# A change to a kernel

A Trainium2 kernel in raw Bass. Each change is traced through the code before it is run; then its result is given, and at the end why.

## The inputs

The reference program's inputs, by name, type and shape:

~~~text
L0_attn_a_x: float32 [2, 1024, 256]
L0_attn_a_wq: float32 [256, 256]
L0_attn_a_wk: float32 [256, 64]
L0_attn_a_wv: float32 [256, 64]
L0_attn_a_wo: float32 [256, 256]
L0_attn_b_Wq: float32 [256, 256]
L0_attn_b_bq: float32 [256]
L0_attn_b_Wk: float32 [256, 256]
L0_attn_b_bk: float32 [256]
L0_attn_b_Wv: float32 [256, 256]
L0_attn_b_bv: float32 [256]
L0_attn_b_Wo: float32 [256, 256]
L0_attn_b_bo: float32 [256]
L0_ffn_w_gate_up: float32 [2048, 256]
L0_ffn_w_down: float32 [256, 1024]
~~~

## The kernel

This version passes the check below. Parts that the changes do not touch are left out, as marked.

~~~python
from collections import namedtuple
from contextlib import ExitStack
import concourse.bass as bass
from concourse import mybir
F32 = mybir.dt.float32
F32R = mybir.dt.float32r
BF16 = mybir.dt.bfloat16
ALU = mybir.AluOpType
ACT = mybir.ActivationFunctionType
AX_X = mybir.AxisListType.X
ds = bass.ds
P = 128
BATCH, SEQ, DIM = 2, 1024, 256
TILES = BATCH * SEQ // P
KC = DIM // P
CHUNK = 4
CHUNKS = TILES // CHUNK
NT = CHUNK * P
# ... lines 19 to 23 left out
PARTS = 3
QB = SEQ // P
# ... lines 26 to 30 left out
MROW = 96
# ... lines 32 to 38 left out
    a.heads, a.kv, a.bias = heads, kv_heads, bias
# ... lines 40 to 43 left out
    a.nqk = (heads + kv_heads) * d
    a.nv = kv_heads * d
    a.row = PARTS * d
    a.blocks = -(-(heads + kv_heads) * a.row // P)
    a.batches = 1 if a.blocks <= 8 else 2
# ... lines 49 to 69 left out
UNITS = max_units()
# ... lines 71 to 79 left out
def wait(eng, sem, value):
    if not isinstance(value, int) or value > 0:
        eng.wait_ge(sem, value)
def past(eng, sem, count):
    eng.wait_ge(sem, count + 1)
def open_counts(eng, *counts):
    for sem in counts:
        eng.nop().then_inc(sem, 1)
def hybrid_layer(nc, x_in, wq_a, wk_a, wv_a, wo_a, wq_b, bq_b, wk_b, bk_b, wv_b, bv_b, wo_b, bo_b,
                 w_gate_up, w_down, rope, out):
    A = attention_shapes(32, 8, False)
    B = attention_shapes(16, 16, True)
# ... lines 92 to 96 left out
    with ExitStack() as ctx:
        def sb(name, shape, dt=F32):
            return ctx.enter_context(nc.sbuf_tensor(name, shape, dt))
# ... lines 100 to 102 left out
        PS = ctx.enter_context(nc.psum_tensor("PS", [P, 8, NT], F32))
        PSB = PS[:, :, :].bitcast(BF16)
# ... lines 105 to 115 left out
        w_gu = w_ffn[:, 0:2 * KC * INTER].rearrange("p (k n) -> p k n", k=KC)
        w_dn = w_ffn[:, 2 * KC * INTER:].rearrange("p (m n) -> p m n", m=MC)
        bias_qkv = sb("bias_qkv", [P, 3 * DIM])
        bias_out = sb("bias_out", [P, DIM])
        rope_sb = sb("rope_sb", [P, QB, 2 * A.d])
        ident = sb("ident", [P, P])
        ident_b = sb("ident_b", [P, P], BF16)
        mask_b = sb("mask_b", [P, P], BF16)
        v_st = sb("v_st", [P, QB, HG, 32])
        mx = sb("mx", [P, 2, QB, HG])
        neg_rest = sb("neg_rest", [P, QB, HG])
        neg_m = sb("neg_m", [P, PARTS, HG, QB], BF16)
        mT = sb("mT", [PARTS * HG * QB, P], BF16)
        o_sb = sb("o_sb", [P, NT])
        rden = sb("rden", [P, 4, HG, 1])
        raw_b = sb("raw_b", [P, 4, KC, DIM])
# ... lines 132 to 137 stand in the diff
            def att_sb(name, shape, dt=F32):
                return attention_ctx.enter_context(nc.sbuf_tensor(name, shape, dt))
            QT = att_sb("QT", [P, 3, HG * SEQ], BF16)
            KT = att_sb("KT", [P, 3, HG * SEQ], BF16)
            v_all = att_sb("v_all", [P, TILES, DIM])
            attn_mem = att_sb("attn_mem", [P, TILES * DIM])
            work = att_sb("work", [P, 3 * HG * NT])
        attn = attn_mem[:, :].rearrange("p (t n) -> p t n", t=TILES)
        parts_T = attn_mem[:, 0:B.blocks * NT // 2].bitcast(BF16).rearrange("p (b t) -> p b t", b=B.blocks)
        PT = work[:, :].rearrange("p (s h q) -> p s h q", s=3, h=HG)
        raw_gu = work[:, 0:16 * DIM].rearrange("p (o n) -> p o n", o=16)
        raw_dn = work[:, 16 * DIM:16 * DIM + 2 * INTER].rearrange("p (o n) -> p o n", o=2)
        w_split = [sb("w_high", [P, 3 * KC * INTER], F32R), sb("w_low", [P, 3 * KC * INTER], F32R)]
        xnT_split = [sb("xnT_high", [P, KC, NT], F32R), sb("xnT_low", [P, KC, NT], F32R)]
        h_split = [sb("h_high", [P, MC, NT], F32R), sb("h_low", [P, MC, NT], F32R)]
        gate_sb = sb("gate_sb", [P, 2, NT])
        h_sb = sb("h_sb", [P, 2, NT])
        w_gu_split = [w[:, 0:2 * KC * INTER].rearrange("p (k n) -> p k n", k=KC) for w in w_split]
        w_dn_split = [w[:, 2 * KC * INTER:3 * KC * INTER].rearrange("p (m n) -> p m n", m=MC) for w in w_split]
        WEIGHT_BANKS_OF = [[raw_gu[:, o + i, k * P:(k + 1) * P] for i in range(4)]
                           for k in range(KC) for o in range(0, 2 * INTER // P, 4)]
        WEIGHT_BANKS_TO = [w_gu[:, k, o * P:(o + 4) * P] for k in range(KC) for o in range(0, 2 * INTER // P, 4)]
        WEIGHT_BANKS_OF += [[raw_dn[:, o, (m + i) * P:(m + i + 1) * P] for i in range(2) for o in range(KC)]
                            for m in range(0, MC, 2)]
        WEIGHT_BANKS_TO += [w_dn[:, m:m + 2, :].rearrange("p m n -> p (m n)") for m in range(0, MC, 2)]
# ... lines 163 to 171 stand in the diff
        ATT = {L: sems(f"att_{L}", att_names) for L in "ab"}
        WO = {L: sems(f"wo_{L}", "split_high split_low at_ready t_ready atT_ready y_ready bias_added x_added") for L in "ab"}
        FFN = [sems(f"ffn{n}", "xn_ready xt_ready x_high x_low gu_ready silu_done h_ready h_high h_low y_ready x_added")
               for n in range(2)]
        s_out = sems("out", "stored")
        block = ctx.enter_context(nc.Block())
        @block.sync
        def _(sp):
            for c in range(CHUNKS):
                wait(sp, s_in.x, 16 * c)
                sp.dma_start(x[:, c * CHUNK:(c + 1) * CHUNK, :],
# ... lines 183 to 193 stand in the diff
                    wait(sp, s.st_ready, 2 * STEPS * (g - 2))
                    wait(sp, s.loaded, 16 * L.loads * g)
                    q_src = scratch[ds(j * (HG * L.row), HG * L.row), ds(seq * SEQ, SEQ)]
                    q_src = q_src.rearrange("(h r) t -> r h t", h=HG)
                    k_src = scratch[ds(j * (L.kh * L.row) + L.heads * L.row, L.kh * L.row), ds(seq * SEQ, SEQ)]
                    k_src = k_src.rearrange("(h r) t -> r h t", h=L.kh)
                    for part, n, row in L.q_runs:
                        dst = QT[row:row + n * L.d, ds(g % 3, 1), :].rearrange("p x (h t) -> p (x h) t", h=HG)
                        sp.dma_start(dst, q_src[part * L.d:(part + n) * L.d, :, :]).then_inc(s.loaded, 16)
                    for part, n, row in L.k_runs:
                        for r in range(n):
                            dst = KT[row + r * L.d:row + (r + 1) * L.d, ds(g % 3, 1), 0:L.kh * SEQ]
                            sp.dma_start(dst.rearrange("p x (h t) -> p (x h) t", h=L.kh),
                                         k_src[part * L.d:(part + 1) * L.d, :, :]).then_inc(s.loaded, 16)
                def load_max(g):
                    sp.wait_ge(s.mT_copied, g + 1)
                    sp.dma_start(scratch_m, mT[:, :]).then_inc(s.m_stored, 16)
                    sp.wait_ge(s.m_stored, g * 16 + 16)
                    sp.dma_start(QT[MROW:MROW + PARTS, ds(g % 3, 1), :].rearrange("p x n -> p (x n)"),
                                 scratch_m.rearrange("(r x) t -> r (x t)", r=PARTS)).then_inc(s.m_loaded, 16)
                def group(g, second=True):
# ... lines 215 to 221 stand in the diff
                load(0)
                load(1)
                load_max(0)
                group(0)
                with sp.Fori(1, L.groups - 2) as g:
                    group(g)
# ... lines 228 to 232 left out
            with sp.Fori(0, CHUNKS) as c:
                past(sp, FFN[1].x_added, c * CHUNK + CHUNK)
                sp.dma_start(out_rows[:, ds(c * CHUNK, CHUNK), :], x[:, ds(c * CHUNK, CHUNK), :])\
                    .then_inc(s_out.stored, 16)
            sp.wait_ge(s_out.stored, 16 * CHUNKS)
        @block.gpsimd
        def _(pool):
            nc.gpsimd.memset(ident[:, :], 1.0).then_inc(s_in.zero, 1)
# ... lines 241 to 247 left out
            nc.gpsimd.tensor_copy(ident_b[:, :], ident[:, :]).then_inc(s_in.const, 1)
# ... lines 249 to 252 left out
            nc.gpsimd.memset(KT[MROW:MROW + PARTS, :, :], 1.0).then_inc(s_in.ones, 1)
# ... lines 254 to 271 left out
            nc.gpsimd.memset(KT[MROW:MROW + PARTS, :, :], 1.0).then_inc(s_in.padded_again, 1)
            attention(B, ATT["b"])
        @block.scalar
        def _(act):
            for dst, src in ((w_qkv_a[:, :, 0:A.nq], wq_a), (w_qkv_a[:, :, A.nq:A.nqk], wk_a),
                             (w_qkv_a[:, :, A.nqk:A.nqk + A.nv], wv_a)):
                act.dma_start(dst, src.rearrange("(k p) n -> p k n", p=P)).then_inc(s_in.wa, 16)
            act.dma_start(rope_sb[:, :, :], rope.rearrange("(t p) n -> p t n", p=P)).then_inc(s_in.rope, 16)
            act.dma_start(raw_gu, w_gate_up.rearrange("(o p) n -> p o n", p=P)).then_inc(s_in.wgu, 16)
            act.dma_start(raw_dn, w_down.rearrange("(o p) n -> p o n", p=P)).then_inc(s_in.wgu, 16)
            for n, w in enumerate((wq_b, wk_b, wv_b, wo_b)):
                act.dma_start(raw_b[:, n, :, :], w.rearrange("(o p) n -> p o n", p=P)).then_inc(s_in.wb, 16)
            for n, b in enumerate((bq_b, bk_b, bv_b)):
                act.dma_start(bias_qkv[:, n * DIM:(n + 1) * DIM], b.partition_broadcast(P)).then_inc(s_in.bias, 16)
            act.dma_start(bias_out[:, :], bo_b.partition_broadcast(P)).then_inc(s_in.bias, 16)
            def spread_of(ln):
                act.wait_ge(ln.aggregated, TILES)
# ... lines 289 to 320 stand in the diff
                    src = PS[:, n % 4, :]
                    if len(dst.shape) == 3:
                        src = src.rearrange("p (k c) -> p k c", k=KC)
                    nc.scalar.activation(dst, src, ACT.Copy).then_inc(s_in.raw_copied, 1)
            def attention(L, s):
                def copy_o(g, c):
                    wait(act, s.pv_done, STEPS * g + (4, STEPS)[c])
                    wait(act, s.ot_ready, 2 * g + c)
                    nc.scalar.activation(o_sb[:, :], PS[:, 6, :], ACT.Copy).then_inc(s.o_copied, 1)
                def copy_mT(g):
                    wait(act, s.mT_ready, g + 1)
                    wait(act, s.m_loaded, 16 * g)
                    nc.scalar.activation(mT[:, :], PSB[0:PARTS * HG * QB, 7, 0:P], ACT.Copy).then_inc(s.mT_copied, 1)
                def group(g, first=False, last=False):
                    for step, (c, j) in enumerate(CHUNK_STEP):
                        off = max(0, j - 4 * c) * P
                        wait(act, s.pv_done, STEPS * g + step - 2)
                        for half in range(2):
                            wait(act, s.st_ready, 2 * STEPS * g + 2 * step + half + 1)
# ... lines 340 to 354 left out
            def out_projection(s, att, L):
                act.wait_ge(att.normed, 2 * L.groups)
                with act.Fori(0, CHUNKS) as c:
                    past(act, s.t_ready, c * CHUNK)
                    for u in range(CHUNK):
                        nc.scalar.activation(xn[:, u, :], attn[:, ds(c * CHUNK + u, 1), :].rearrange("p x n -> p (x n)"),
                                             ACT.Copy).then_inc(s.at_ready, 1)
# ... lines 362 to 364 left out
            def feed_forward(f):
# ... lines 366 to 373 left out
                def chunk(c, last=False):
                    for m in range(MC):
                        act.wait_ge(f.gu_ready, MC * c + m + 1)
                        past(act, f.h_ready, MC * c + max(0, m - 1))
                        nc.scalar.activation(gate_sb[:, m % 2, :], PS[:, 2 + 2 * (m % 2), :],
                                             ACT.Silu).then_inc(f.silu_done, 1)
                        if m > 0:
                            h_high(c, m - 1)
                    h_high(c, MC - 1)
                    if not last:
                        x_high(c + 1)
# ... lines 385 to 402 left out
        def _(dve):
            nc.vector.memset(eps[:, :], EPS).then_inc(s_in.const, 1)
            nc.vector.memset(parts[:, :, :], 0.0).then_inc(s_in.const, 1)
            for t in range(TILES):
# ... lines 407 to 409 left out
            def norm_factors(ln):
                dve.wait_ge(ln.stats, TILES)
                for t in range(TILES):
                    nc.vector.bn_aggr(mean_var[:, t, :], stats[:, t, :]).then_inc(ln.aggregated, 1)
                dve.wait_ge(ln.spread, 1)
                nc.vector.reciprocal(rstd[:, :], spread[:, :]).then_inc(ln.ready, 1)
                dve.wait_ge(ln.ready, 1)
            def x_tile(t):
                return x[:, ds(t, 1), :].rearrange("p x n -> p (x n)")
            def normed(dst, t):
                return nc.vector.tensor_scalar(dst, x_tile(t), mean_var[:, ds(t, 1), 0], rstd[:, ds(t, 1)],
# ... lines 421 to 487 stand in the diff
                    for n in UNIT_RUNS[run]:
                        i, which, heads, k0, w = UNITS[n]
                        wait(dve, s.s_ready, len(UNITS) * g + n + 1)
                        nc.vector.tensor_reduce(mx[:, which, i, heads[0]:heads[0] + len(heads)],
                                                PS[:, 4 + n % 2, 0:len(heads) * w].rearrange("p (h k) -> p h k", k=w),
                                                axis=AX_X, op=ALU.max).then_inc(s.s_reduced, 1)
                def negate_max(g):
                    wait(dve, s.s_reduced, len(UNITS) * (g + 1))
# ... lines 496 to 498 left out
                    rest = neg_rest[:, :, :].rearrange("p i h -> p h i")
                    wait(dve, s.neg_step, 4 * g + 1)
                    wait(dve, s.mT_ready, g)
                    nc.vector.tensor_scalar(neg_m[:, 0, :, :], m, -1.0, None, ALU.mult).then_inc(s.neg_step, 1)
                    wait(dve, s.neg_step, 4 * g + 2)
                    nc.vector.scalar_tensor_tensor(out=rest, in0=m, scalar=-1.0, in1=neg_m[:, 0, :, :],
                                                   op0=ALU.mult, op1=ALU.subtract).then_inc(s.neg_step, 1)
                    wait(dve, s.neg_step, 4 * g + 3)
                    nc.vector.tensor_copy(neg_m[:, 1, :, :], rest).then_inc(s.neg_step, 1)
                    wait(dve, s.neg_step, 4 * g + 4)
                    nc.vector.tensor_tensor(neg_m[:, 2, :, :], rest, neg_m[:, 1, :, :],
                                            ALU.subtract).then_inc(s.neg_ready, 1)
                def stage_v(g):
                    wait(dve, s.pv_done, STEPS * g)
                    src = v_all[:, ds((g // L.per_seq) * QB, QB), ds((g % L.per_seq) * (L.kh * D), L.kh * D)]
                    nc.vector.tensor_copy(v_st[:, :, 0:L.kh, 0:D],
                                          src.rearrange("p t (h d) -> p t h d", d=D)).then_inc(s.v_staged, 1)
                def normalise(g, c):
                    wait(dve, s.ot_ready, 2 * g + c + 1)
                    o = PS[:, 7, :].rearrange("p (t h r) -> p t h r", t=4, h=HG)
                    wait(dve, s.normed, 2 * g + c)
                    nc.vector.reciprocal(rden[:, :, :, :], o[:, :, :, D:D + 1]).then_inc(s.rden_ready, 1)
                    wait(dve, s.rden_ready, 2 * g + c + 1)
                    dst = attn[:, ds((g // L.per_seq) * QB + 4 * c, 4), ds((g % L.per_seq) * (HG * D), HG * D)]
                    nc.vector.tensor_tensor(dst.rearrange("p t (h d) -> p t h d", d=D), o[:, :, :, 0:D],
                                            rden[:, :, :, :].broadcast_to([P, 4, HG, D]),
                                            ALU.mult).then_inc(s.normed, 1)
                def group(g, first=False, one_ahead=True, two_ahead=True):
                    for step in range(STEPS):
# ... lines 528 to 531 left out
                            reduce_units(g + 2, step + LEAD - STEPS)
                        if step == BEHIND - 1:
                            stage_v(g)
                        if step == 3 and not first:
                            normalise(g - 1, 1)
                        if step == STEPS - LEAD - 1 and one_ahead:
                            negate_max(g + 1)
# ... lines 539 to 545 stand in the diff
                    reduce_units(0, run)
                negate_max(0)
                for run in range(LEAD):
                    reduce_units(1, run)
                group(0, first=True)
                with dve.Fori(1, L.groups - 2) as g:
# ... lines 552 to 555 left out
            def out_projection(s, ln, bias):
                open_counts(dve, s.x_added)
                with dve.Fori(0, CHUNKS) as c:
                    t0 = c * CHUNK
                    past(dve, s.y_ready, t0)
                    for u in range(CHUNK):
# ... lines 562 to 565 left out
                        if bias:
                            nc.vector.tensor_tensor(x_tile(t0 + u), x_tile(t0 + u), bias_out[:, :],
                                                    ALU.add).then_inc(s.bias_added, 1)
                    for i in range(SPLITS):
                        dve.wait_ge(s.split_high, c * SPLITS + i + 1)
                        piece = ds(c * (SPLITS * NT) + i * NT, NT)
                        nc.vector.tensor_tensor(w_split[1][:, piece], w_ffn[:, piece], w_split[0][:, piece].bitcast(F32),
                                                ALU.subtract).then_inc(s.split_low, 1)
                    for u in range(CHUNK):
                        past(dve, s.y_ready, t0 + u + 1)
                        if bias:
                            dve.wait_ge(s.bias_added, t0 + u + 1)
                        nc.vector.tensor_tensor(x_tile(t0 + u), x_tile(t0 + u), PS[:, 4 + u, 0:DIM],
                                                ALU.add).then_inc(s.x_added, 1)
                    for u in range(CHUNK):
                        past(dve, s.x_added, t0 + u + 1)
                        nc.vector.bn_stats(stats[:, ds(t0 + u, 1), :].rearrange("p x n -> p (x n)"),
                                           x_tile(t0 + u)).then_inc(ln.stats, 1)
            def feed_forward(f, ln):
                open_counts(dve, f.h_ready, f.h_low, f.x_low, f.x_added)
                def norm(c, u):
                    wait(dve, f.xt_ready, KC * c)
                    normed(xn[:, u, :], c * CHUNK + u).then_inc(f.xn_ready, 1)
# ... lines 589 to 597 left out
                def chunk(c, last=False):
                    for m in range(MC):
                        dve.wait_ge(f.silu_done, MC * c + m + 1)
                        past(dve, f.h_low, MC * c + max(0, m - 1))
                        nc.vector.tensor_tensor(h_sb[:, m % 2, :], gate_sb[:, m % 2, :], PS[:, 3 + 2 * (m % 2), :],
                                                ALU.mult).then_inc(f.h_ready, 1)
                        if m > 0:
                            h_low(c, m - 1)
                        if 0 < m <= CHUNK and not last:
                            norm(c + 1, m - 1)
                    h_low(c, MC - 1)
                    if not last:
                        x_low(c + 1)
                    for u in range(CHUNK):
                        t = c * CHUNK + u
                        past(dve, f.y_ready, t + 1)
                        nc.vector.tensor_tensor(x_tile(t), x_tile(t), PS[:, 6 + u % 2, 0:DIM],
                                                ALU.add).then_inc(f.x_added, 1)
                        if ln is not None:
                            past(dve, f.x_added, t + 1)
                            nc.vector.bn_stats(stats[:, ds(t, 1), :].rearrange("p x n -> p (x n)"),
                                               x_tile(t)).then_inc(ln.stats, 1)
# ... lines 620 to 633 left out
            dve.wait_ge(s_in.bias, 64)
            qkv(B, QKV["b"])
            attention(B, ATT["b"], QKV["b"])
            out_projection(WO["b"], LN[3], True)
            norm_factors(LN[3])
            feed_forward(FFN[1], None)
        @block.tensor
        def _(pe):
            pe.wait_ge(s_in.const, 4)
# ... lines 643 to 687 stand in the diff
                for n, blocks in enumerate(WEIGHT_BANKS_OF):
                    wait(pe, s_in.raw_copied, n - 3)
                    for i, src in enumerate(blocks):
                        last = nc.tensor.transpose(PS[:, n % 4, i * P:(i + 1) * P], src, ident[:, :])
                    last.then_inc(s_in.raw_T, 1)
            def attention(L, s, q):
                def QTg(g):
                    return QT[:, ds(g % 3, 1), :].rearrange("p x n -> p (x n)")
                def KTg(g):
                    return KT[:, ds(g % 3, 1), :].rearrange("p x n -> p (x n)")
                def k_head(h):
                    return h if L.kh > 1 else 0
                def scores(g, units):
                    qt, kt = QTg(g), KTg(g)
                    for n in units:
                        if n == 0:
                            wait(pe, s.loaded, 16 * L.loads * (g + 1))
                        i, which, heads, k0, w = UNITS[n]
                        wait(pe, s.s_reduced, len(UNITS) * g + n - 1)
                        for x0, h in enumerate(heads):
# ... lines 708 to 710 left out
                            last = nc.tensor.matmul(dst, qt[0:MROW, h * SEQ + i * P:h * SEQ + (i + 1) * P],
                                                    kt[0:MROW, kcol:kcol + w], start=True, stop=not diagonal)
                            if diagonal:
                                last = nc.tensor.matmul(dst[:, w - P:w], ident_b[:, :], mask_b[:, :],
                                                        start=False, stop=True)
                        last.then_inc(s.s_ready, 1)
                def scores_T(g, step, half):
# ... lines 718 to 720 left out
                    if step == 0 and half == 0:
                        wait(pe, s.m_loaded, 16 * (g + 1))
                    wait(pe, s.exp_done, 2 * STEPS * g + 2 * step + half - 1)
                    for h in (2 * half, 2 * half + 1):
                        kcol, qcol = k_head(h) * SEQ + j * P, h * SEQ + c * NT
                        last = nc.tensor.matmul(PS[:, h, off:NT], kt[:, kcol:kcol + P], qt[:, qcol + off:qcol + NT],
                                                start=True, stop=True)
                    last.then_inc(s.st_ready, 1)
                def weigh(g, step):
# ... lines 730 to 737 left out
                    else:
                        wait(pe, s.exp_done, 2 * STEPS * g + 2 * step + 2)
                    for h in range(HG):
                        last = nc.tensor.matmul(PS[32 * h:32 * (h + 1), 6, off:NT], v_st[:, j, k_head(h), :],
                                                PT[:, step % 3, h, off:NT], start=(j == 0), stop=(j == 4 * c + 3))
                    last.then_inc(s.pv_done, 1)
                def transpose_o(g, c):
                    wait(pe, s.o_copied, 2 * g + c + 1)
                    if c == 0:
                        wait(pe, s.normed, 2 * g)
                    elif isinstance(g, int) and g == L.groups - 1:
                        wait(pe, s.normed, 2 * g + 1)
                    else:
                        wait(pe, s.mT_copied, g + 2)
                    for i in range(4):
                        last = nc.tensor.transpose(PS[:, 7, i * P:(i + 1) * P], o_sb[:, i * P:(i + 1) * P], ident[:, :])
                    last.then_inc(s.ot_ready, 1)
                def transpose_max(g):
                    wait(pe, s.neg_ready, g + 1)
                    wait(pe, s.normed, 2 * g - 1)
                    nc.tensor.transpose(PSB[0:PARTS * HG * QB, 7, 0:P], neg_m[:, :, :, :].rearrange("p r h i -> p (r h i)"),
                                        ident_b[:, :]).then_inc(s.mT_ready, 1)
                def group(g, first=False, one_ahead=True, two_ahead=True):
                    for step in range(STEPS):
# ... lines 762 to 771 left out
                        elif not first:
                            weigh(g - 1, step - BEHIND + STEPS)
                        scores(ahead, units[2:])
                        if step == 2 and not first:
                            transpose_o(g - 1, 1)
                        if step == 6:
# ... lines 778 to 784 stand in the diff
                transpose_max(0)
                for run in range(LEAD):
                    scores(1, UNIT_RUNS[run])
                group(0, first=True)
                with pe.Fori(1, L.groups - 2) as g:
                    group(g)
# ... lines 791 to 795 left out
            def out_projection(s, w):
                open_counts(pe, s.t_ready, s.y_ready)
                with pe.Fori(0, CHUNKS) as c:
                    t0 = c * CHUNK
                    for u in range(CHUNK):
                        pe.wait_ge(s.at_ready, t0 + u + 1)
                        nc.tensor.transpose(PS[:, u, 0:P], xn[:, u, 0:P], ident[:, :])
                        nc.tensor.transpose(PS[:, u, P:DIM], xn[:, u, P:DIM], ident[:, :]).then_inc(s.t_ready, 1)
                    past(pe, s.x_added, t0)
                    for u in range(CHUNK):
                        pe.wait_ge(s.atT_ready, t0 + u + 1)
                        for k in range(KC):
                            last = nc.tensor.matmul(PS[:, 4 + u, 0:DIM], xnT[:, k, u * P:(u + 1) * P], w[:, k, :],
                                                    start=(k == 0), stop=(k == KC - 1))
                        last.then_inc(s.y_ready, 1)
            def feed_forward(f, wo):
# ... lines 812 to 816 left out
                def transpose_x(c):
                    past(pe, f.x_low, KC * c)
                    for k in range(KC):
                        for u in range(CHUNK):
                            if k == 0:
                                pe.wait_ge(f.xn_ready, CHUNK * c + u + 1)
                            last = nc.tensor.transpose(PS[:, k, u * P:(u + 1) * P], xn[:, u, k * P:(k + 1) * P],
                                                       ident[:, :])
                        last.then_inc(f.xt_ready, 1)
                def gate_up(c):
                    for m in range(MC):
                        past(pe, f.h_ready, MC * c + max(0, m - 1))
                        for half in range(2):
                            col = half * INTER + m * P
                            for k in range(KC):
                                if m == 0 and half == 0:
                                    past(pe, f.x_low, KC * c + k + 1)
                                last = split_products([w[:, k, col:col + P] for w in w_gu_split],
# ... lines 835 to 837 left out
                def down(c):
                    for u in range(CHUNK):
                        past(pe, f.x_added, CHUNK * c + max(0, u - 1))
                        for m in range(MC):
                            if u == 0:
                                past(pe, f.h_low, MC * c + m + 1)
                            last = split_products([h[:, m, u * P:(u + 1) * P] for h in h_split],
# ... lines 845 to 867 left out
def _rope_table(seq, d, theta=10000.0):
# ... lines 869 to 871 left out
    cos, sin = np.cos(phase), np.sin(phase)
# ... lines 873 to 886 left out
~~~

## The check

Each version is built for the chip and then run in the instruction-level simulator with its race detector on. The run must end, and the outputs must be finite and agree with the reference within bounds. A version can fail by a data race, a semaphore race, a deadlock, NaN or inf, wrong values, a read of memory that it has not written, or a refusal by the build. The simulator fills memory that was never written with NaN and refuses most reads of bytes that still belong to an earlier tile.

## Change 1, to the kernel above

~~~diff
--- before.py
+++ after.py
@@ -132,6 +132,7 @@
         xn = sb("xn", [P, CHUNK, DIM])
         xnT = sb("xnT", [P, KC, NT])
         qk = sb("qk", [P, 2, 2 * DIM])
+        qk_rest = sb("qk_rest", [P, 2, 2 * DIM])
         qk_rot = sb("qk_rot", [P, A.nqk])
         parts = sb("parts", [P, 2, B.blocks * P], BF16)
         with ExitStack() as attention_ctx:
@@ -163,9 +164,14 @@
         WEIGHT_BANKS_OF += [[raw_b[:, n, o, k * P:(k + 1) * P] for k in range(KC) for o in range(KC)]
                             for n in range(4)]
         WEIGHT_BANKS_TO += [w_qkv_b[:, :, n * DIM:(n + 1) * DIM] for n in range(3)] + [w_out_b[:, :, :]]
+        def by_head(L, buffer, u):
+            return buffer[:, u % 2, 0:L.nqk].rearrange("p (h d) -> p h d", d=L.d)
+        def part(L, u):
+            return parts[:, u % 2, 0:(L.heads + L.kv) * L.row].rearrange("p (h r d) -> p h r d", r=PARTS, d=L.d)
         s_in = sems("start", "x wa rope wb wgu bias zero const pad ones padded_again raw_T raw_copied")
         LN = [sems(f"ln{n}", "stats aggregated spread ready") for n in range(4)]
-        qkv_names = "xn_ready xt_ready xnT_ready qkv_ready qk_read v_read rotated own parts_ready pt_ready pt_copied stored"
+        qkv_names = ("xn_ready xt_ready xnT_ready qkv_ready qk_read v_read own rotated part0 rest part1 parts_ready "
+                     "pt_ready pt_copied stored_even stored_odd")
         att_names = ("loaded m_stored m_loaded s_ready s_reduced st_ready exp_done masked pv_done v_staged o_copied "
                      "ot_ready rden_ready normed neg_step neg_ready mT_ready mT_copied")
         QKV = {L: sems(f"qkv_{L}", qkv_names) for L in "ab"}
@@ -183,11 +189,13 @@
                              x_rows[:, c * CHUNK:(c + 1) * CHUNK, :]).then_inc(s_in.x, 16)
             sp.dma_start(w_out_a[:, :, :], wo_a.rearrange("(k p) n -> p k n", p=P)).then_inc(s_in.wa, 16)
             def store_parts(L, q, scratch):
-                open_counts(sp, q.stored)
+                open_counts(sp, q.stored_even, q.stored_odd)
                 rows = scratch.rearrange("(b p) t -> p b t", p=P)
                 with sp.Fori(0, CHUNKS) as c:
-                    past(sp, q.pt_copied, c * (CHUNK * L.batches) + CHUNK * L.batches)
-                    sp.dma_start(rows[:, :, ds(c * NT, NT)], parts_T[:, 0:L.blocks, :]).then_inc(q.stored, 16)
+                    for half, stored in enumerate((q.stored_even, q.stored_odd)):
+                        past(sp, q.pt_copied, (c * CHUNK + (half + 1) * CHUNK // 2) * L.batches)
+                        sp.dma_start(rows[:, :, ds(c * NT + half * NT // 2, NT // 2)],
+                                     parts_T[:, 0:L.blocks, half * NT // 2:(half + 1) * NT // 2]).then_inc(stored, 16)
             def attention(L, s, q, scratch):
                 def load(g):
                     seq, j = g // L.per_seq, g % L.per_seq
@@ -215,7 +223,8 @@
                     if second:
                         load(g + 2)
                     load_max(g + 1)
-                past(sp, q.stored, 16 * CHUNKS)
+                past(sp, q.stored_even, 16 * CHUNKS)
+                past(sp, q.stored_odd, 16 * CHUNKS)
                 sp.wait_ge(s_in.ones, 2)
                 if L is B:
                     sp.wait_ge(s_in.padded_again, 3)
@@ -289,32 +298,45 @@
                 nc.scalar.activation(spread[:, :], mean_var[:, :, 1], ACT.Sqrt, bias=eps[:, 0:1]).then_inc(ln.spread, 1)
             def qkv(L, q):
                 open_counts(act, q.xnT_ready, q.pt_copied)
-                with act.Fori(0, CHUNKS) as c:
-                    t0 = c * CHUNK
-                    def copy_xT(u):
-                        past(act, q.xt_ready, t0 + u + 1)
-                        past(act, q.qkv_ready, t0)
-                        nc.scalar.activation(xnT[:, :, u * P:(u + 1) * P],
-                                             PS[:, u % 2, 0:DIM].rearrange("p (k t) -> p k t", k=KC),
-                                             ACT.Copy).then_inc(q.xnT_ready, 1)
-                    def copy_parts(u):
-                        n = L.blocks // L.batches
-                        for k in range(L.batches):
-                            past(act, q.pt_ready, t0 * L.batches + u * L.batches + k + 1)
-                            if u == 0 and k == 0:
-                                past(act, q.stored, c * 16)
-                            bank = 6 + (u * L.batches + k) % 2
-                            nc.scalar.activation(parts_T[:, k * n:(k + 1) * n, u * P:(u + 1) * P],
-                                                 PSB[:, bank, 0:n * P].rearrange("p (b t) -> p b t", b=n),
-                                                 ACT.Copy).then_inc(q.pt_copied, 1)
-                    copy_xT(0)
-                    copy_xT(1)
-                    for u in range(CHUNK):
-                        if u + 2 < CHUNK:
-                            copy_xT(u + 2)
-                        if u > 0:
-                            copy_parts(u - 1)
-                    copy_parts(CHUNK - 1)
+                def copy_xT(t0, u):
+                    past(act, q.xt_ready, t0 + u + 1)
+                    slot = u % CHUNK
+                    nc.scalar.activation(xnT[:, :, slot * P:(slot + 1) * P],
+                                         PS[:, u % 2, 0:DIM].rearrange("p (k t) -> p k t", k=KC),
+                                         ACT.Copy).then_inc(q.xnT_ready, 1)
+                def part0(t0, u):
+                    act.wait_ge(q.rotated, t0 + u + 1)
+                    past(act, q.pt_ready, (t0 + max(0, u - 1)) * L.batches)
+                    nc.scalar.activation(part(L, u)[:, :, 0, :], by_head(L, qk, u), ACT.Copy).then_inc(q.part0, 1)
+                def part1(t0, u):
+                    act.wait_ge(q.rest, t0 + u + 1)
+                    nc.scalar.activation(part(L, u)[:, :, 1, :], by_head(L, qk_rest, u), ACT.Copy).then_inc(q.part1, 1)
+                def copy_parts(t0, u):
+                    n = L.blocks // L.batches
+                    for k in range(L.batches):
+                        past(act, q.pt_ready, (t0 + u) * L.batches + k + 1)
+                        if u % 2 == 0 and k == 0:
+                            past(act, (q.stored_even, q.stored_odd)[u // 2], t0 // CHUNK * 16)
+                        bank = 6 + (u * L.batches + k) % 2
+                        nc.scalar.activation(parts_T[:, k * n:(k + 1) * n, u * P:(u + 1) * P],
+                                             PSB[:, bank, 0:n * P].rearrange("p (b t) -> p b t", b=n),
+                                             ACT.Copy).then_inc(q.pt_copied, 1)
+                def chunk(t0, last=False):
+                    for u in range(CHUNK):
+                        if not last or u + 1 < CHUNK:
+                            part0(t0, u + 1)
+                        if not last:
+                            copy_xT(t0, u + 4)
+                        if not last or u + 1 < CHUNK:
+                            part1(t0, u + 1)
+                        copy_parts(t0, u)
+                for u in range(4):
+                    copy_xT(0, u)
+                part0(0, 0)
+                part1(0, 0)
+                with act.Fori(0, CHUNKS - 1) as c:
+                    chunk(c * CHUNK)
+                chunk((CHUNKS - 1) * CHUNK, last=True)
             def transposed_weights():
                 for n, dst in enumerate(WEIGHT_BANKS_TO):
                     act.wait_ge(s_in.raw_T, n + 1)
@@ -421,67 +443,67 @@
                                                ALU.subtract, ALU.mult)
             def qkv(L, q):
                 open_counts(dve, q.qk_read, q.v_read, q.parts_ready)
-                own = 3 if L.bias else 6
                 H = L.heads + L.kv
-                with dve.Fori(0, CHUNKS) as c:
-                    t0 = c * CHUNK
-                    def norm(u):
-                        past(dve, q.xt_ready, t0 + max(0, u - 1))
-                        normed(xn[:, u % 2, :], t0 + u).then_inc(q.xn_ready, 1)
-                    def project(u):
-                        t = t0 + u
-                        base = t * own
-                        src = PS[:, 2 + 2 * (u % 2), 0:L.nqk]
-                        r, rest = qk[:, 0, 0:L.nqk], qk[:, 1, 0:L.nqk]
-                        past(dve, q.qkv_ready, t + 1)
-                        if L.bias:
-                            nc.vector.tensor_tensor(r, src, bias_qkv[:, 0:L.nqk], ALU.add).then_inc(q.qk_read, 1)
-                            nc.vector.tensor_tensor(v_all[:, ds(t, 1), :].rearrange("p x n -> p (x n)"),
-                                                    PS[:, 3 + 2 * (u % 2), 0:L.nv], bias_qkv[:, L.nqk:L.nqk + L.nv],
-                                                    ALU.add).then_inc(q.v_read, 1)
-                            past(dve, q.qk_read, t + 1)
-                            k = 0
-                        else:
-                            nc.vector.tensor_copy(v_all[:, ds(t, 1), 0:L.nv].rearrange("p x n -> p (x n)"),
-                                                  PS[:, 2 + 2 * (u % 2), L.nqk:L.nqk + L.nv]).then_inc(q.v_read, 1)
-                            cos = rope_sb[:, ds(t % QB, 1), 0:L.d].broadcast_to([P, H, L.d])
-                            nc.vector.tensor_tensor(r.rearrange("p (h d) -> p h d", d=L.d),
-                                                    src.rearrange("p (h d) -> p h d", d=L.d), cos,
-                                                    ALU.mult).then_inc(q.own, 1)
-                            pairs = "p (h d e) -> p h d e"
-                            rot = qk_rot[:, :].rearrange(pairs, h=H, e=2)
-                            raw = src.rearrange(pairs, h=H, e=2)
-                            sin = rope_sb[:, ds(t % QB, 1), L.d:2 * L.d].rearrange("p x (d e) -> p x d e", e=2)
-                            nc.vector.tensor_tensor(rot[:, :, :, 0], raw[:, :, :, 1],
-                                                    sin[:, :, :, 0].broadcast_to([P, H, L.d // 2]),
-                                                    ALU.mult).then_inc(q.own, 1)
-                            nc.vector.tensor_tensor(rot[:, :, :, 1], raw[:, :, :, 0],
-                                                    sin[:, :, :, 1].broadcast_to([P, H, L.d // 2]),
-                                                    ALU.mult).then_inc(q.qk_read, 1)
-                            dve.wait_ge(q.own, base + 2)
-                            past(dve, q.qk_read, t + 1)
-                            nc.vector.tensor_tensor(r, r, qk_rot[:, :], ALU.add).then_inc(q.own, 1)
-                            dve.wait_ge(q.own, base + 3)
-                            k = 3
-                        part = parts[:, u % 2, 0:H * L.row].rearrange("p (h r d) -> p h r d", r=PARTS, d=L.d)
-                        r3 = r.rearrange("p (h d) -> p h d", d=L.d)
-                        rest3 = rest.rearrange("p (h d) -> p h d", d=L.d)
-                        past(dve, q.pt_ready, (t0 + max(0, u - 1)) * L.batches)
-                        nc.vector.tensor_copy(part[:, :, 0, :], r3).then_inc(q.own, 1)
-                        dve.wait_ge(q.own, base + k + 1)
-                        past(dve, q.parts_ready, t)
-                        nc.vector.tensor_tensor(rest3, r3, part[:, :, 0, :], ALU.subtract).then_inc(q.own, 1)
-                        dve.wait_ge(q.own, base + k + 2)
-                        nc.vector.tensor_copy(part[:, :, 1, :], rest3).then_inc(q.own, 1)
-                        dve.wait_ge(q.own, base + k + 3)
-                        nc.vector.tensor_tensor(part[:, :, 2, :], rest3, part[:, :, 1, :],
-                                                ALU.subtract).then_inc(q.parts_ready, 1)
-                    norm(0)
-                    norm(1)
-                    for u in range(CHUNK):
-                        if u + 2 < CHUNK:
-                            norm(u + 2)
-                        project(u)
+                def norm(t0, u):
+                    past(dve, q.xt_ready, t0 + max(0, u - CHUNK + 1))
+                    normed(xn[:, u % CHUNK, :], t0 + u).then_inc(q.xn_ready, 1)
+                def project(t0, u):
+                    t = t0 + u
+                    src = PS[:, 2 + 2 * (u % 2), 0:L.nqk]
+                    r = qk[:, u % 2, 0:L.nqk]
+                    past(dve, q.qkv_ready, t + 1)
+                    past(dve, q.parts_ready, t0 + max(0, u - 1))
+                    if L.bias:
+                        nc.vector.tensor_tensor(r, src, bias_qkv[:, 0:L.nqk], ALU.add).then_inc(q.rotated, 1)
+                        nc.vector.tensor_tensor(v_all[:, ds(t, 1), :].rearrange("p x n -> p (x n)"),
+                                                PS[:, 3 + 2 * (u % 2), 0:L.nv], bias_qkv[:, L.nqk:L.nqk + L.nv],
+                                                ALU.add).then_inc(q.v_read, 1)
+                        return
+                    cos = rope_sb[:, ds(t % QB, 1), 0:L.d].broadcast_to([P, H, L.d])
+                    nc.vector.tensor_tensor(r.rearrange("p (h d) -> p h d", d=L.d),
+                                            src.rearrange("p (h d) -> p h d", d=L.d), cos,
+                                            ALU.mult).then_inc(q.own, 1)
+                    wait(dve, q.rotated, t)
+                    pairs = "p (h d e) -> p h d e"
+                    rot = qk_rot[:, :].rearrange(pairs, h=H, e=2)
+                    raw = src.rearrange(pairs, h=H, e=2)
+                    sin = rope_sb[:, ds(t % QB, 1), L.d:2 * L.d].rearrange("p x (d e) -> p x d e", e=2)
+                    nc.vector.tensor_tensor(rot[:, :, :, 0], raw[:, :, :, 1],
+                                            sin[:, :, :, 0].broadcast_to([P, H, L.d // 2]),
+                                            ALU.mult).then_inc(q.own, 1)
+                    nc.vector.tensor_tensor(rot[:, :, :, 1], raw[:, :, :, 0],
+                                            sin[:, :, :, 1].broadcast_to([P, H, L.d // 2]),
+                                            ALU.mult).then_inc(q.qk_read, 1)
+                    nc.vector.tensor_copy(v_all[:, ds(t, 1), 0:L.nv].rearrange("p x n -> p (x n)"),
+                                          PS[:, 2 + 2 * (u % 2), L.nqk:L.nqk + L.nv]).then_inc(q.v_read, 1)
+                    dve.wait_ge(q.own, t * 2 + 2)
+                    past(dve, q.qk_read, t + 1)
+                    nc.vector.tensor_tensor(r, r, qk_rot[:, :], ALU.add).then_inc(q.rotated, 1)
+                def rest(t0, u):
+                    dve.wait_ge(q.part0, t0 + u + 1)
+                    nc.vector.tensor_tensor(by_head(L, qk_rest, u), by_head(L, qk, u), part(L, u)[:, :, 0, :],
+                                            ALU.subtract).then_inc(q.rest, 1)
+                def part2(t0, u):
+                    dve.wait_ge(q.part1, t0 + u + 1)
+                    nc.vector.tensor_tensor(part(L, u)[:, :, 2, :], by_head(L, qk_rest, u), part(L, u)[:, :, 1, :],
+                                            ALU.subtract).then_inc(q.parts_ready, 1)
+                def chunk(t0, last=False):
+                    for u in range(CHUNK):
+                        more = not last or u + 1 < CHUNK
+                        if more:
+                            project(t0, u + 1)
+                        part2(t0, u)
+                        if not last:
+                            norm(t0, u + 4)
+                        if more:
+                            rest(t0, u + 1)
+                for u in range(CHUNK):
+                    norm(0, u)
+                project(0, 0)
+                rest(0, 0)
+                with dve.Fori(0, CHUNKS - 1) as c:
+                    chunk(c * CHUNK)
+                chunk((CHUNKS - 1) * CHUNK, last=True)
             def attention(L, s, q):
                 D = L.d
                 def reduce_units(g, run):
@@ -539,7 +561,8 @@
                         if step == 7:
                             normalise(g, 0)
                 past(dve, q.v_read, TILES)
-                past(dve, q.stored, 16 * CHUNKS)
+                past(dve, q.stored_even, 16 * CHUNKS)
+                past(dve, q.stored_odd, 16 * CHUNKS)
                 if L is B:
                     nc.vector.memset(v_st[:, :, :, D:D + 1], 1.0).then_inc(s_in.ones, 1)
                 for run in range(STEPS):
@@ -643,45 +666,50 @@
             pe.wait_ge(s_in.wa, 16 * 4)
             def qkv(L, q, w):
                 open_counts(pe, q.xt_ready, q.qkv_ready, q.pt_ready)
-                with pe.Fori(0, CHUNKS) as c:
-                    t0 = c * CHUNK
-                    def transpose_x(u):
-                        pe.wait_ge(q.xn_ready, t0 + u + 1)
-                        past(pe, q.xnT_ready, t0 + max(0, u - 1))
-                        nc.tensor.transpose(PS[:, u % 2, 0:P], xn[:, u % 2, 0:P], ident[:, :])
-                        nc.tensor.transpose(PS[:, u % 2, P:DIM], xn[:, u % 2, P:DIM], ident[:, :])\
-                            .then_inc(q.xt_ready, 1)
-                    def project(u):
-                        past(pe, q.xnT_ready, t0 + u + 1)
-                        past(pe, q.qk_read, t0 + max(0, u - 1))
-                        past(pe, q.v_read, t0 + max(0, u - 1))
-                        pieces = [(0, 0, L.nqk + L.nv)] if L.nqk + L.nv <= NT else [(0, 0, L.nqk), (1, L.nqk, L.nv)]
-                        for bank, n0, n in pieces:
-                            for k in range(KC):
-                                last = nc.tensor.matmul(PS[:, 2 + 2 * (u % 2) + bank, 0:n],
-                                                        xnT[:, k, u * P:(u + 1) * P], w[:, k, n0:n0 + n],
-                                                        start=(k == 0), stop=(k == KC - 1))
-                        last.then_inc(q.qkv_ready, 1)
-                    def transpose_parts(u):
-                        n = L.blocks // L.batches
-                        past(pe, q.parts_ready, t0 + u + 1)
-                        for k in range(L.batches):
-                            b = u * L.batches + k
-                            past(pe, q.pt_copied, t0 * L.batches + max(0, b - 1))
-                            for i in range(n):
-                                last = nc.tensor.transpose(PSB[:, 6 + b % 2, i * P:(i + 1) * P],
-                                                           parts[:, u % 2, (k * n + i) * P:(k * n + i + 1) * P],
-                                                           ident_b[:, :])
-                            last.then_inc(q.pt_ready, 1)
-                    transpose_x(0)
-                    transpose_x(1)
-                    for u in range(CHUNK):
-                        if u + 2 < CHUNK:
-                            transpose_x(u + 2)
-                        project(u)
-                        if u > 0:
-                            transpose_parts(u - 1)
-                    transpose_parts(CHUNK - 1)
+                def transpose_x(t0, u):
+                    pe.wait_ge(q.xn_ready, t0 + u + 1)
+                    past(pe, q.xnT_ready, t0 + max(0, u - 1))
+                    for k in range(KC):
+                        last = nc.tensor.transpose(PS[:, u % 2, k * P:(k + 1) * P],
+                                                   xn[:, u % CHUNK, k * P:(k + 1) * P], ident[:, :])
+                    last.then_inc(q.xt_ready, 1)
+                def project(t0, u):
+                    past(pe, q.xnT_ready, t0 + u + 1)
+                    past(pe, q.rotated if L.bias else q.qk_read, t0 + max(0, u - 1))
+                    past(pe, q.v_read, t0 + max(0, u - 1))
+                    pieces = [(0, 0, L.nqk), (1, L.nqk, L.nv)] if L.bias else [(0, 0, L.nqk + L.nv)]
+                    slot = u % CHUNK
+                    for bank, n0, n in pieces:
+                        for k in range(KC):
+                            last = nc.tensor.matmul(PS[:, 2 + 2 * (u % 2) + bank, 0:n],
+                                                    xnT[:, k, slot * P:(slot + 1) * P], w[:, k, n0:n0 + n],
+                                                    start=(k == 0), stop=(k == KC - 1))
+                    last.then_inc(q.qkv_ready, 1)
+                def transpose_parts(t0, u):
+                    n = L.blocks // L.batches
+                    past(pe, q.parts_ready, t0 + u + 1)
+                    for k in range(L.batches):
+                        b = u * L.batches + k
+                        past(pe, q.pt_copied, t0 * L.batches + max(0, b - 1))
+                        for i in range(n):
+                            last = nc.tensor.transpose(PSB[:, 6 + b % 2, i * P:(i + 1) * P],
+                                                       parts[:, u % 2, (k * n + i) * P:(k * n + i + 1) * P],
+                                                       ident_b[:, :])
+                        last.then_inc(q.pt_ready, 1)
+                def chunk(t0, last=False):
+                    for u in range(CHUNK):
+                        if not last:
+                            transpose_x(t0, u + 4)
+                        if not last or u + 2 < CHUNK:
+                            project(t0, u + 2)
+                        transpose_parts(t0, u)
+                for u in range(2):
+                    transpose_x(0, 2 * u)
+                    transpose_x(0, 2 * u + 1)
+                    project(0, u)
+                with pe.Fori(0, CHUNKS - 1) as c:
+                    chunk(c * CHUNK)
+                chunk((CHUNKS - 1) * CHUNK, last=True)
             def transpose_weights():
                 pe.wait_ge(s_in.wgu, 32)
                 pe.wait_ge(s_in.wb, 64)
@@ -778,7 +806,7 @@
                             transpose_o(g, 0)
                         if step == MT_STEP and one_ahead:
                             transpose_max(g + 1)
-                past(pe, q.qk_read, TILES)
+                past(pe, q.rotated if L.bias else q.qk_read, TILES)
                 past(pe, q.v_read, TILES)
                 past(pe, q.pt_copied, TILES * L.batches)
                 scores(0, range(len(UNITS)))
~~~

### Trace

1. The hunks in order.
- SBUF: new `qk_rest` [P, 2, 512] F32, 4096 bytes per partition.
- Helpers `by_head` and `part`. The `qkv` semaphore names gain `rotated part0 rest part1` and `stored` splits into `stored_even stored_odd`: 12 become 16 per layer.
- SP `store_parts`: two half-width DMAs per chunk. SP and DVE attention wait on both store counts.
- ACT `qkv`: `part0` and `part1` are copied here, and `copy_xT` loses `past(act, q.qkv_ready, t0)`. The schedule is pipelined across chunks, with the last chunk peeled.
- DVE `qkv`: `norm` over four `xn` slots, `project`, `rest`, `part2`. `qk` is now double buffered and `own` counts 2 per tile.
- PE `qkv`: `transpose_x` (banks 0-1), `project` (banks 2-5), `transpose_parts` (banks 6-7). It waits on `q.rotated if L.bias else q.qk_read`, and so does the entry to PE attention.

2. Shapes. A: d=8, nqk=320, nv=64, 40*24=960 columns, 8 blocks, batches 1. B: d=16, nqk=512, nv=256, 12 blocks, batches 2. `qk_rest` holds 512 per slot, so both layers fit. A writes 384 columns to one bank. B takes two pieces, 512 and 256, one bank each. The hidden SBUF allocations keep an exact total from being formed. The named semaphores sum to 13+16+32+36+16+22+1=136, below the 256 on the core that the Trainium skill's overview gives, of which some are reserved.

3. Stores. Is a half overwritten while its DMA reads it? `copy_parts` at u=0 waits `stored_even` past 16c and at u=2 waits `stored_odd` past 16c. SP waits for `pt_copied` at 4c+2 and 4c+4 tiles, times batches. For c=1, the even DMA needs 6 tiles, and tile 4 was copied only after `stored_even` reached 17. Each semaphore therefore has one DMA in flight, as the Trainium skill's DMA page demands for a count in 16s. Closed by `past(act, (q.stored_even, q.stored_odd)[u // 2], t0 // CHUNK * 16)`.

4. The removed `qkv_ready` wait in `copy_xT`. Tile 4 writes `xnT` slot 0, which `project(0)` reads. `copy_xT(0, 4)` waits `xt_ready` past 5, raised by `transpose_x(0, 4)`. PE issues that after `project(0, 0)` and `project(0, 1)`. The Trainium skill's TensorE page says matmuls start and complete in program order, so slot 0 has been read. Middle trip t0=4, u=1: tile 9 writes slot 1, and tile 5's project was issued three steps earlier. Closed.

5. `xn` and banks 0-1. `norm(0, 4)` waits `xt_ready` past 1, so slot 0 was transposed. `transpose_x(0, 4)` waits `xnT_ready` past 3, so bank 0's tile 2 was copied. In layer B the first four norms overwrite `xn` slots last read by FFN transposes. `norm_factors` first waits for stats that follow the last `x_added`, which follows those transposes. Closed.

6. `qk`, `qk_rest` and `parts` reuse. `project(0, 2)` rewrites `qk` slot 0 after `parts_ready` past 1. Tile 0's `part2` waited for `part1`, which waited for `rest`, which waited for `part0`, so every reader of `qk` slot 0 has finished. The same wait frees `qk_rest` slot 0 before `rest(0, 2)`. `part0(0, 2)` waits `pt_ready` past 1*batches, so tile 0's blocks were transposed. At u=4 the count is t0+3, consistent with this.

7. First write of `parts` by ACT, after DVE's memset. Could `part0(0, 0)` run before the zeroing? PE waits `s_in.const` 4 before its first transpose. DVE `project(0, 0)` waits for PE's `qkv_ready`, and ACT waits for `rotated` 1. If the four counts include the printed memset increment, this chain orders it. Some of the other `const` increments lie in lines left out.

8. Layer A DVE chain. `own` is raised by the cosine product and the first rotation, so `dve.wait_ge(q.own, t * 2 + 2)` covers both: 2 for t=0, 12 for t=5. The second rotation is covered by `past(dve, q.qk_read, t + 1)`. `wait(dve, q.rotated, t)` protects `qk_rot` from the previous tile's add. `rotated` is used there with a plain count, as it is in ACT's `act.wait_ge(q.rotated, t0 + u + 1)`.

9. Layer A progress, first trips. PE: transposes 0 and 1, project 0, transposes 2 and 3, project 1, then transpose 4. Transpose 4 needs norm 4, which follows DVE project 1 and part2 0. part2 0 needs ACT part1 0, which needs DVE rest 0 and ACT part0 0. None of them needs transpose 4. ACT then does part0 1, copy 4, part1 1, copy_parts 0, and PE project 2 and transpose_parts 0 feed these. The peeled chunk stops at `u + 2 < CHUNK` on PE and `u + 1 < CHUNK` on ACT and DVE, so 16 tiles are made and consumed. No cycle for A, where the PE read guard is `qk_read`, an opened count.

10. Layer B read guard. `B = attention_shapes(16, 16, True)` makes `L.bias` true, so PE runs `past(pe, q.rotated if L.bias else q.qk_read, t0 + max(0, u - 1))` on `rotated`. `past` is `eng.wait_ge(sem, count + 1)`, which suits a count that begins at 1 through `open_counts`. Which counts are opened? DVE: `open_counts(dve, q.qk_read, q.v_read, q.parts_ready)`. ACT: `xnT_ready`, `pt_copied`. PE: `xt_ready`, `qkv_ready`, `pt_ready`. SP: the two stores. `rotated` is in none of them, and its plain waits in step 8 agree with a start at 0.

11. Values for B. PE `project(0, 0)`: t0=0, u=0, so the wait is `rotated` >= 1. The only B increment is the bias add, `nc.vector.tensor_tensor(r, src, bias_qkv[:, 0:L.nqk], ALU.add).then_inc(q.rotated, 1)`. It stands behind `past(dve, q.qkv_ready, t + 1)` with t=0, that is `qkv_ready` >= 2. PE opened `qkv_ready` at 1, and the second increment is the last matmul of this same `project(0, 0)`. PE waits for DVE's tile 0 and DVE waits for PE's tile 0. ACT stops after its `copy_xT` calls for tiles 0 and 1, because PE never issues transposes 2 and 3.

12. The entry to B's PE attention shows the same offset: `past(pe, q.rotated if L.bias else q.qk_read, TILES)` asks for 17, while 16 tiles give 16 increments. That alone would also hang, later.

13. Ranking. The `xnT` reuse, the buffer reuse and the split stores close by steps 3 to 6. Layer A has no failure in the printed lines. Layer B's first projection closes a cycle on every schedule, before any B data is made. The forecast is a deadlock: `rotated` at 0 against a wait for 1.

Verdict before the run: it deadlocks (chance of passing: 3 in 100).

### Result

The version deadlocked.

~~~text
DeadlockException: Deadlock detected!
simulate(): machine quiescent with 7 timeline(s) still parked — deadlock:
  Core 0: DVE waits for PE, PE waits for DVE.
  The program has branches, so an instruction said to be still to come may never run.
  Core 0: DVE is stuck at I-3364 (EventSemaphore, just before kernel.py:457): qkv_b_qkv_ready (Sem148) is 1 and must be >= 2. PE I-7045 (Matmult, kernel.py:684) would add 1, but comes 4 instructions after I-7041, where PE is stuck; 7 more instructions would add to it.
  Core 0: PE is stuck at I-7041 (EventSemaphore, just before kernel.py:684): qkv_b_rotated (Sem152) is 0 and must be >= 1. DVE I-3365 (TensorTensor, kernel.py:457) would add 1, but comes 1 instruction after I-3364, where DVE is stuck; 7 more instructions would add to it.
  Core 0: ACT is stuck at I-1293 (Activation, kernel.py:304): qkv_b_xt_ready (Sem146) is 3 and must be >= 4. PE I-7049 (Matmult, kernel.py:673) would add 1, but comes 7 instructions after I-7041, where PE is stuck; 5 more instructions would add to it.
  Core 0: PL is stuck at I-585 (EventSemaphore, just before kernel.py:273): att_b_exp_done (Sem185) is 0 and must be >= 2. ACT I-1448 (Activation, kernel.py:362) would add 1, but comes 72 instructions after I-1293, where ACT is stuck; 71 more instructions would add to it.
  Core 0: SP is stuck at I-9643 (FusedRegOps, just before kernel.py:197): qkv_b_pt_copied (Sem158) is 1 and must be >= 5. ACT I-1333 (Activation, kernel.py:321) would add 1, but comes 15 instructions after I-1293, where ACT is stuck; 15 more instructions would add to it.
~~~

## Trying a fix

Steps 10 to 12 found it: PE at `qkv_b_rotated` 0, needing 1, and DVE at `qkv_b_qkv_ready` 1, needing 2, are that cycle. `past` adds one to the unopened `rotated`. Layer B needs `wait` at both PE sites; opening the count would shift the plain ACT and DVE waits.

~~~diff
--- before.py
+++ after.py
@@ -676,5 +676,8 @@
                 def project(t0, u):
                     past(pe, q.xnT_ready, t0 + u + 1)
-                    past(pe, q.rotated if L.bias else q.qk_read, t0 + max(0, u - 1))
+                    if L.bias:
+                        wait(pe, q.rotated, t0 + max(0, u - 1))
+                    else:
+                        past(pe, q.qk_read, t0 + max(0, u - 1))
                     past(pe, q.v_read, t0 + max(0, u - 1))
                     pieces = [(0, 0, L.nqk), (1, L.nqk, L.nv)] if L.bias else [(0, 0, L.nqk + L.nv)]
@@ -807,5 +810,8 @@
                         if step == MT_STEP and one_ahead:
                             transpose_max(g + 1)
-                past(pe, q.rotated if L.bias else q.qk_read, TILES)
+                if L.bias:
+                    wait(pe, q.rotated, TILES)
+                else:
+                    past(pe, q.qk_read, TILES)
                 past(pe, q.v_read, TILES)
                 past(pe, q.pt_copied, TILES * L.batches)
~~~

PE projects tiles 0 and 1 without a `rotated` wait, and tile 2 waits for 1, the bias add that read bank 2. The opened `v_read` still holds the first projection until DVE enters the layer. Attention entry asks for 16, which 16 tiles supply. No buffer or semaphore is added. The remaining risk is a layer B fault with two batches that the early stop hid; the traced order shows none. Chance of passing: 88 in 100.

The patched version passed the check.

The pass confirms that layer B's projection and attention entry run to the end with the plain counts, two batches included; the patched version was not run on a chip. The patch cures the fault and gives up no part of the change. The second hunk was not tested alone: by the code, 16 increments could not have met 17. No other printed `past` on `rotated` remains to mend.

## Why change 1 failed

The deciding rule is the code's own convention: `past` waits for `count + 1`, so it suits only a count raised to 1 by `open_counts`. Before the change, layer B's bias add raised `qk_read`, which DVE opens, so the same guard matched its count.

A chip would hang too: the Trainium skill's hang page names unsatisfiable semaphore waits as a usual cause (not run there).

The trace in hindsight. The trace's forecast was right, and by the real cause. Steps 10 and 11 decided it; the message bears out both waits and ACT's stop at tile 2.

Step 1, "gain `rotated part0 rest part1`": `rotated` was already in the old list of 12; `part0`, `rest`, `part1` and the split store give 16. Step 4, "issued three steps earlier": tile 5's project comes at t0=0, u=3, two steps of `u` before t0=4, u=1, not three. Step 13, "before any B data is made": `xt_ready` at 3 shows B's tiles 0 and 1 already transposed.

Step 12's second hang follows from the failing code, though the first one kept the run from reaching it; the patched version asks for 16 there. Step 7 rested partly on left-out `const` increments. Layer A got through its projections, as step 9 forecast. Its words "PE project 2 and transpose_parts 0 feed these" are wrong in part: project 2 feeds none of the four ACT calls listed there; `transpose_parts` 0 feeds `copy_parts` 0, and transpose 4 feeds copy 4.

To carry over. When a `past` guard is moved to another semaphore, on any path, check whether that semaphore is in an `open_counts` list. If it is not, wait for the plain count, as the other waits on it do.
